# A change to a kernel

A Trainium2 kernel in raw Bass. Each change is traced through the code before it is run; then its result is given, and at the end why.

## The inputs

The reference program's inputs, by name, type and shape:

~~~text
x: float32 [3125, 128]
src: int32 [100000]
dst: int32 [100000]
edge_type_200: int32 [100000]
edge_weight1: float32 [100000, 1]
L0_gnn_V1: float32 [8, 128, 128]
L0_gnn_comp1: float32 [200, 8]
L0_gnn_loop1: float32 [128, 128]
L0_gnn_bias1: float32 [128]
L0_gnn_V2: float32 [8, 128, 128]
L0_gnn_comp2: float32 [200, 8]
L0_gnn_loop2: float32 [128, 128]
L0_gnn_bias2: float32 [128]
L1_gnn_W1: float32 [128, 128]
L1_gnn_b1: float32 [128]
L1_gnn_W2: float32 [128, 128]
L1_gnn_b2: float32 [128]
~~~

## The kernel

This version passes the check below. Parts that the changes do not touch are left out, as marked.

~~~python
from contextlib import ExitStack
import concourse.bass as bass
import numpy as np
from concourse import mybir
ALU = mybir.AluOpType
ACT = mybir.ActivationFunctionType
AX = mybir.AxisListType
F32, F16, BF16, I32, U8 = mybir.dt.float32, mybir.dt.float16, mybir.dt.bfloat16, mybir.dt.int32, mybir.dt.uint8
P = 128
N, D, E, R, NB = 3125, 128, 100000, 200, 8
GROUPS = -(-N // P)
LAST_ROWS = N - (GROUPS - 1) * P
TILES = 784
GATHERED = -(-E // P)
RAW = 7
XG = 5
QUAD = 4
QUADS = -(-GROUPS // QUAD)
PASS = 7
PASSES = 3
LAST_BLOCKS = GROUPS - PASSES * PASS
FIRST_EARLY = 10
STATIC = FIRST_EARLY + QUADS - 1
UNIT_AT = {(STATIC + i, 2): QUADS - 1 + i for i in range(6)}
UNIT_AT.update({at: QUADS + 5 + i for i, at in enumerate(((22, 1), (22, 2), (22, 3), (23, 0), (23, 1), (23, 2), (23, 3), (24, 0), (24, 1)))})
UNITS = PASSES * QUADS
# ... lines 27 to 33 stand in the diff
CHUNKS = TILES // CHUNK
CPG = 4
NODES = P // CPG
SRC_BLOCKS = GROUPS
TW = 7
MAX_AT = NODES - 1
CN = MAX_AT + TW
MARGIN = CN + 2
ZW = MARGIN + P + CN + 1
KEYS = SRC_BLOCKS * TW
HALF = CHUNK // 2
HALVES = CHUNKS * 2
HALF_MAX_AT = 13
HN = HALF_MAX_AT + TW
PE_ROW = CHUNK + 2
HALF_ROW = HALF + 1
PICK_HALVES = ((0, 13), (13, 12))
PICK_SIXTHS = (((0, 5), (5, 9), (9, 13)), ((13, 17), (17, 21), (21, 25)))
PICKED = 22 * CPG
SOURCES = 4
SPLIT_GROUPS = 5
FIRST_PICK, END_PICK = CPG + 1, CHUNKS - 2
COEF_RING = 8
ET = 8
ET_CHUNKS = TILES // ET
RH = R // 2
TYPE_ROWS, TYPE_COLS = 125, E // 125
PAD_DST = 4000
EPS = 1e-5
def after(eng, sem, value):
    if isinstance(value, int) and value <= 0:
        return
    eng.wait_ge(sem, value)
def quad_slabs(q):
    return min(QUAD, GROUPS - q * QUAD) if isinstance(q, int) else QUAD
def is_group(g, number):
    return isinstance(g, int) and g == number
class Chain:
    def __init__(self, eng, sem, base=0):
        self.eng, self.sem, self.at, self.count = eng, sem, base, 0
    def link(self, ins):
        self.at, self.count = self.at + 1, self.count + 1
        ins.then_inc(self.sem, 1)
        self.eng.wait_ge(self.sem, self.at)
def semaphore(nc, t, ctx, name):
    if t.second_branch and t.numbers:
        return ctx.enter_context(nc.semaphore(name, num=t.numbers.pop()))
    made = ctx.enter_context(nc.semaphore(name))
    if t.first_branch:
        t.numbers.append(made.num)
    return made
def flat(ap):
    return ap.rearrange("p a b -> p (a b)")
def one(ap, g):
    if isinstance(g, int):
        return ap[:, g, :]
    return ap[:, bass.ds(g, 1), :].rearrange("p a b -> p (a b)")
def prepare(nc, io, t):
    x, src, dst, norm = io["x"], io["src"], io["dst"], io["edge_weight1"]
    with ExitStack() as ctx:
        sb = lambda n, s, d: ctx.enter_context(nc.sbuf_tensor("pre_" + n, s, d))
        sem = lambda n: ctx.enter_context(nc.semaphore("pre_" + n))
        raw_src, raw_dst = sb("raw_src", [P, RAW, P], I32), sb("raw_dst", [P, RAW, P], I32)
        raw_norm = sb("raw_norm", [P, RAW, P], F32)
        src_f, dst_f = sb("src_f", [P, RAW, P], F32), sb("dst_f", [P, RAW, P], F32)
        stats, mv = sb("stats", [P, GROUPS, 6], F32), sb("mv", [P, GROUPS, 2], F32)
        rstd, shift = sb("rstd", [P, GROUPS], F32), sb("shift", [P, GROUPS], F32)
        t_max, t_min = sb("t_max", [P, RAW], F32), sb("t_min", [P, RAW], F32)
        diag = [sb(f"diag{i}", [P, RAW, P], F32) for i in range(2)]
        lowest, highest = sb("lowest", [P, TILES], F32), sb("highest", [1, TILES], F32)
        n0, start = sb("window_lo", [P, TILES], F32), sb("chunk_lo", [P, CHUNKS + 2], F32)
        half_lo, half_copy = sb("half_lo", [P, HALVES + 4], F32), sb("half_copy", [1, CHUNKS + 2, 2, 2], F32)
        at_f, edge_f, copy_f = sb("at_f", [1, TILES], F32), sb("edge_f", [1, CHUNKS], F32), sb("copy_f", [1, CHUNKS + 2, 2], F32)
        half_at, half_edge = sb("half_at", [1, CHUNKS, HALF], F32), sb("half_edge", [1, CHUNKS], F32)
        copy_base, nodes32 = sb("copy_base", [1, GROUPS, CPG, 2], F32), sb("nodes32", [1, GROUPS, CPG], F32)
        wrong, bad = sb("wrong", [1, 2 * TILES + 9 * CHUNKS], F32), sb("bad", [1, 1], F32)
        ia, fa = sb("ia", [P, TILES], I32), sb("fa", [P, TILES], F32)
        comp = sb("comp", [RH, 2, 2 * NB], F32)
        rest = sb("rest", [RH, 2, 2 * NB], F32)
        raw_type, type_byte = sb("raw_type", [TYPE_ROWS, TYPE_COLS], I32), sb("type_byte", [TYPE_ROWS, TYPE_COLS], U8)
# ... lines 114 to 189 left out
        def _(pool):
# ... lines 191 to 225 left out
            for i in range(FIRST_TILES):
# ... lines 227 to 414 left out
    def __init__(self, nc, t, ctx, name, layer, whole=True):
        self.nc, self.t, self.layer, self.in_chunks = nc, t, layer, not whole
# ... lines 417 to 534 left out
def relational_layer(nc, io, t, layer, rows_in, rows_out):
    name = f"rel{layer}"
    with ExitStack() as ctx:
# ... lines 538 to 588 left out
                body(g, g % 2)
            ends = (FIRST_EARLY, STATIC) if layer else (GROUPS - 3,)
            for begin, end in zip((4,) + ends, ends):
                loop[0] = begin
                with eng.Fori(begin // 2, end // 2) as pair:
                    for parity in range(2):
                        body(pair * 2 + parity, parity)
            for g in range(ends[-1], GROUPS):
                body(g, g % 2)
        def chunks_of(g):
            return CHUNKS - (GROUPS - 1) * CPG if is_group(g, GROUPS - 1) else CPG
        def makes(g, j):
            return layer == 0 and not (isinstance(g, int) and g * CPG + j + AHEAD >= ET_CHUNKS)
        loop = [0]
        def unit_of(g, j):
            if layer == 0:
                return None
            if isinstance(g, int):
                return UNIT_AT.get((g, j))
            return g - FIRST_EARLY if loop[0] == FIRST_EARLY and j == 2 else None
        def blocks_of(u):
            first = u // QUADS * PASS if isinstance(u, int) else 0
            return first, first + PASS
        def bank(b, n):
            return b[:, 0:n * CN].rearrange("p (a n) -> p a n", n=CN)
        def half_bank(b):
            return b[:, 0:SRC_BLOCKS * HN].rearrange("p (a n) -> p a n", n=HN)
        def first_picks(c):
            return isinstance(c, int) and FIRST_PICK <= c < END_PICK and c % 2 == 1
        def number(g, j):
            return 2 * g - 2 + j // 2
        def gathers(s, late=False):
            return CHUNK if late else CHUNK - (1 if layer == 1 else s % 2)
        def landings(half, s, late=False):
            if layer == 1 and late:
                return PICKED // 2 * (gathers(s) * 16) + (half - PICKED // 2) * (CHUNK * 16)
            if layer == 0 and s % 2 == 1:
                return half * (CHUNK * 16) if isinstance(half, int) and half < 3 else half * (gathers(s) * 16) + 2 * 16
            return half * (gathers(s) * 16)
        @block.gpsimd
        def _(pool):
            g_ = nc.gpsimd
            def stage(which, c):
                n = (2, 2, 4)[which] * CHUNK
                g_.tensor_copy(idx[which][:, :], t.idx[:, bass.ds(c * CHUNK, n)]).then_inc(idx_ready, 1)
            def half_way(c):
                if layer == 0:
                    hold(pool, co.product_done, c)
                else:
                    hold(pool, picked, 2 * c - 10 if not (isinstance(c, int) and 2 * c - 10 > 2 * PICKED) else 2 * PICKED)
            def chunk(m, s, is_end=False, late=False):
                c = m * SLOTS_RING + s
                hold(pool, edges_done, c - (SLOTS_RING - 1))
                landed = (ring_even, ring_odd)[s % 2]
                hold(pool, landed, landings(m * (SLOTS_RING // 2) + s // 2, s, late))
                if s in (0, 2, 4):
                    hold(pool, idx_ready, m * 3 + (s // 2 - 2))
                if not is_end and s in (0, 2, 6):
                    stage({0: 1, 2: 2, 6: 0}[s], c + 2)
                which, start = (s // 2, s % 2) if s < 4 else (2, s - 4)
                for i in range(gathers(s, late)):
                    if isinstance(c, int) and c * CHUNK + i >= GATHERED:
                        break
                    if i == HALF:
                        half_way(c)
                    n = start * CHUNK + i
                    g_.indirect_dma_start(ring[:, s * CHUNK + i, :], None, rows_in,
                                          bass.IndirectOffsetOnAxis(ap=idx[which][:, n:n + 1], axis=0)).then_inc(landed, 16)
            def ahead_of(c, h):
                if layer == 0:
                    begun = {(5, 0): 1, (5, 1): 3, (6, 0): 5, (6, 1): 6, (7, 0): 7, (7, 1): 8}
                    hold(pool, co.product_done, begun.get((c, h), 0))
                elif c == 3:
                    hold(pool, split_done, 4 + h)
                elif c >= 4 and h == 1:
                    hold(pool, picked, 2 * c - 4)
                elif c >= 4:
                    hold(pool, picked if c == 4 else edges_done, 2 if c == 4 else c - 4)
            for c in range(FIRST_TILES // CHUNK if layer == 0 else 0, SLOTS_RING):
                landed = (ring_even, ring_odd)[c % 2]
                hold(pool, landed, landings(c // 2, c))
                if c == SLOTS_RING - 2:
                    stage(0, SLOTS_RING)
                for i in range(c * CHUNK, c * CHUNK + gathers(c)):
                    if i % HALF == 0:
                        ahead_of(c, i // HALF % 2)
                    g_.indirect_dma_start(ring[:, i, :], None, rows_in, bass.IndirectOffsetOnAxis(ap=t.idx[:, i:i + 1], axis=0))\
                      .then_inc(landed, 16)
            rounds = CHUNKS // SLOTS_RING
            with pool.Fori(1, PICKED // SLOTS_RING if layer else rounds) as m:
                for s in range(SLOTS_RING):
                    chunk(m, s)
            if layer == 1:
                for s in range(SLOTS_RING):
                    chunk(PICKED // SLOTS_RING, s, late=True)
            for s in range(CHUNKS % SLOTS_RING):
                chunk(rounds, s, is_end=True, late=layer == 1)
        if layer == 0:
            @block.sync
            def _(sp):
                for m in range(AHEAD):
                    co.load(sp, m, m % 4)
                def load_sources(g, j):
                    k, s = number(g + 1, j), j // 2
                    after(sp, pick_ready, 2 * k - 2)
                    rows = io["src"].rearrange("(a n) -> a n", a=1)
                    sp.dma_start(src_row[s][:, :], rows[:, bass.ds((g * CPG + (CPG + j)) * (CHUNK * P) + (CHUNK - 1) * P, P)].to_broadcast([P, P]))\
                      .then_inc(src_in[s], 16)
                def store_slab(q, parity):
                    sp.dma_start(t.A_dram[bass.ds(q, 1), :, :].rearrange("a p (b n) -> (a p) b n", n=P),
                                 A[parity][:, :, MARGIN:MARGIN + P]).then_inc(a_out, 16)
                def group(g, parity):
                    for j in range(chunks_of(g)):
                        if makes(g, j):
                            co.load(sp, g * CPG + (j + AHEAD), (j + AHEAD) % 4)
                        if j % 2 == 1 and not (isinstance(g, int) and not first_picks((g + 1) * CPG + j)):
                            load_sources(g, j)
                        if j == 1 and not is_group(g, 0):
                            sp.wait_ge(a_kept, (g * CPG + 1) * 2)
                            store_slab(g - 1, 1 - parity)
                groups(sp, group)
                sp.wait_ge(a_kept, HALVES)
                store_slab(GROUPS - 1, (GROUPS - 1) % 2)
                sp.wait_ge(a_out, 16 * GROUPS)
        else:
            @block.sync
            def _(sp):
                def load_sources(k, s):
                    after(sp, pick_ready, 2 * (k - (SOURCES - 1)))
                    rows = io["src"].rearrange("(a n) -> a n", a=1)
                    sp.dma_start(src_row[s][:, :], rows[:, bass.ds(k * (CHUNK * P) + (CHUNK - 1) * P, P)].to_broadcast([P, P]))\
                      .then_inc(src_in[s], 16)
                def load_early(u, s):
                    b0, b1 = blocks_of(u)
                    q = u % QUADS if isinstance(u, int) else u
                    n = quad_slabs(q)
                    sp.wait_ge(early_done, u - 1 + EARLY_BIAS)
                    sp.dma_start(t.early_slots[s][:, 0:n, :, :].rearrange("p n b d -> p n (b d)"),
                                 t.A_dram[bass.ds(q * QUAD, n), :, b0 * P:b1 * P].rearrange("n p d -> p n d")).then_inc(early_in[s], 16)
                    if b0 == 0:
                        sp.wait_ge(early_kept, u + EARLY_BIAS)
                        sp.dma_start(root_row[:, 0:n * P], t.root_dram[bass.ds(q * QUAD, n), :].rearrange("(a n) d -> a (n d)", a=1).to_broadcast([P, n * P]))\
                          .then_inc(row_in, 16)
                def group(g, parity):
                    for j in range(chunks_of(g)):
                        c = g * CPG + j
                        if not (isinstance(c, int) and c + (SOURCES - 1) >= PICKED):
                            load_sources(c + (SOURCES - 1), (j + SOURCES - 1) % SOURCES)
                        own = unit_of(g, 2) if j == 0 else None
                        if own is not None and not (isinstance(own, int) and own > 2 * QUADS - 3):
                            load_early(own, parity)
                        here = unit_of(g, j)
                        if isinstance(here, int) and 2 * QUADS - 4 < here < UNITS - 1:
                            load_early(here + 1, (here + 1) % 2)
                for k in range(SOURCES - 1):
                    load_sources(k, k)
                sp.wait_ge(roots_kept, 1)
                sp.dma_start(t.root_dram[:, :], roots_t).then_inc(roots_out, 16)
                sp.wait_ge(roots_out, 16)
                groups(sp, group)
                for q in range(2):
                    sp.wait_ge(early_done, UNITS - 1 + q + EARLY_BIAS)
                    s = (UNITS + q) % 2
                    sp.dma_start(t.early_slots[s][:, :, 0:LAST_BLOCKS, :].rearrange("p n b d -> p n (b d)"),
                                 t.A_dram[q * QUAD:(q + 1) * QUAD, :, PASSES * PASS * P:].rearrange("n p d -> p n d")).then_inc(t.last_in[q], 16)
        @block.vector
        def _(dve):
# ... lines 756 to 903 left out
        def _(pe):
# ... lines 905 to 950 left out
            def sum_edges(g, c, j, at):
# ... lines 952 to 956 left out
                pe.wait_ge((ring_even, ring_odd)[s], landings(g * (CPG // 2) + (j // 2 + 1), j, late) - 16 * max(0, gathers(j, late) - n))
# ... lines 958 to 1350 left out
        self.layer = 1 if last else 0
# ... lines 1352 to 1722 left out
~~~

## The check

Each version is built for the chip and then run in the instruction-level simulator with its race detector on. The run must end, and the outputs must be finite and agree with the reference within bounds. A version can fail by a data race, a semaphore race, a deadlock, NaN or inf, wrong values, a read of memory that it has not written, or a refusal by the build. The simulator fills memory that was never written with NaN and refuses most reads of bytes that still belong to an earlier tile.

## Change 1, to the kernel above

~~~diff
--- before.py
+++ after.py
@@ -27,7 +27,7 @@
 EARLY_BIAS = 2
 SLOTS = 5
 CARRIED_SLABS, FIRST_CARRIED, CARRIED_BLOCKS = 2, 16, 24
-FIRST_TILES = 32
+FIRST_TILES = 16
 CHUNK = 8
 SLOTS_RING = 8
 RING = SLOTS_RING * CHUNK
~~~

### Trace

1. The diff has one hunk: `FIRST_TILES` goes from 32 to 16. Two printed uses read it. One is `for i in range(FIRST_TILES):` in `prepare`'s gpsimd block. The other is `for c in range(FIRST_TILES // CHUNK if layer == 0 else 0, SLOTS_RING)` in the gpsimd block of `relational_layer`. Touched are the `ring` slots of tiles 16 to 31, `t.idx` columns 16 to 31, and the semaphores `ring_even` and `ring_odd`. `landings` and `gathers` are not altered, and no shape changes.

2. Which tiles are issued where? The body of the `prepare` loop is left out. The layer-0 loop starts at chunk `FIRST_TILES // CHUNK`, which was 32 // 8 = 4 and is now 16 // 8 = 2. Chunks below that start must come from elsewhere, and the count of trips in `prepare` matches them: 32 tiles before, 16 now. Chunks 2 and 3 thus move into the layer loop.

3. How many gathers does a moved chunk make? The inner loop is `for i in range(c * CHUNK, c * CHUNK + gathers(c))`, and `gathers` returns `CHUNK - (1 if layer == 1 else s % 2)` when not late.
 - For c=2 that is 8, tiles 16 to 23.
 - For c=3 it is 7, tiles 24 to 30. Tile 31 falls out. Under the old constant it was inside `range(32)`.

4. Does the accounting know of this? For odd s in layer 0, `landings` returns `half * (CHUNK * 16)` when half < 3, otherwise `half * (gathers(s) * 16) + 2 * 16`. Its constants can be tested against the old schedule, with chunks 1 and 3 full and chunk 5 short.
 - After chunk 1: 128, and the formula gives 1 * 128.
 - After chunks 1 and 3: 256, and the formula gives 2 * 128.
 - After chunks 1, 3 and 5: 256 + 112 = 368, and the formula gives 3 * 112 + 32 = 368.
 The fit is exact, and it confirms that the left-out loop issued full chunks 1 and 3 on `ring_odd`. The `2 * 16` is the one extra gather of each of two full odd chunks.

5. New schedule on `ring_odd`: chunk 1 full gives 8 * 16 = 128. Chunk 3 gives 7 * 16 = 112. The total before chunk 5 is 240.

6. The Pool queue by hand in the layer loop:
 - c=2: `hold(pool, landed, landings(1, 2))` asks `ring_even` for 128; chunk 0 gives 128 and it passes. `ahead_of` uses `begun.get((2, h), 0)`, so 0. Eight gathers are issued.
 - c=3: `landings(1, 3)` is 128 on `ring_odd`, which chunk 1 meets. `ahead_of` again asks 0. Seven gathers are issued.
 - c=4: `landings(2, 4)` is 256 on `ring_even`; chunks 0 and 2 give 256 and it passes. Eight gathers are issued.
 - c=5: `landings(2, 5)` is 2 * 128 = 256 on `ring_odd`, against 240 from every gather issued so far.
 Can another increment supply the 16 missing? The printed increments of `ring_odd` are the `.then_inc(landed, 16)` of gathers on this same queue, and the next of them follows this hold. SWDGE posts the full 16 per DMA and no more, as the Trainium skill's DMA page says, so 240 stays 240. Pool stands still.

7. Might `hold` drop the wait? Its body is left out. The PE side gives an independent check: `pe.wait_ge((ring_even, ring_odd)[s], landings(g * (CPG // 2) + (j // 2 + 1), j, late) - 16 * max(0, gathers(j, late) - n))`. For chunk 3 (g=0, j=3) this is `landings(2, 3)` = 256, less 16 * max(0, 7 - n). For n of 7 or more the demand is 256, again over 240. If Pool did go on, chunk 5's completions could fill that count, and tile 31 would be read from a slot no gather wrote. That path depends on the hold vanishing.

8. Is tile 31 supplied by the pick path instead? `FIRST_PICK` is CPG + 1 = 5, and `first_picks(c)` needs c >= 5, so chunk 3 is not picked. Its last tile has no visible source, a second fault in the same place.

9. Operands of the moved gathers: `t.idx[:, i:i + 1]` for i from 16 to 30 and `ring[:, i, :]` lie in the same ranges that the old schedule used. How the `t.idx` writes are ordered with them is in left-out lines. No new space is taken.

10. Weighing: the unseen idx order could at most be a possible race, and tile 31's missing data would be met only past the blocked wait. The `ring_odd` shortfall of 16 at chunk 5 holds on every schedule: Pool waits for 256 with 240 available, and the PE's wait for the last of chunk 3 cannot be met either. The forecast is a hang in layer 0.

Verdict before the run: it deadlocks (chance of passing: 3 in 100).

### Result

The version deadlocked.

~~~text
DeadlockException: Deadlock detected!
simulate(): machine quiescent with 6 timeline(s) still parked — deadlock:
  Core 0: PL waits for an instruction of its own.
  The program has branches, so an instruction said to be still to come may never run.
  Core 0: PL is stuck at I-575 (EventSemaphore, just before kernel.py:675): ring_odd (Sem101) is 240 and must be >= 256. PL I-580 (DMACopy, kernel.py:675) would add 16, but comes 3 instructions after this wait, on the same engine; 47 more instructions would add to it.
  Core 0: ACT is stuck at I-8534 (EventSemaphore, just before kernel.py:1136): rel0_z_done (Sem157) is 3 and must be >= 4. PE I-3075 (Matmult, kernel.py:1048) would add 1, but comes 16 instructions after I-3043, where PE is stuck; 30 more instructions would add to it.
  Core 0: PE is stuck at I-3043 (EventSemaphore, just before kernel.py:1048): ring_odd (Sem101) is 240 and must be >= 256. PL I-580 (DMACopy, kernel.py:675) would add 16, but comes 3 instructions after I-575, where PL is stuck; 47 more instructions would add to it.
  Core 0: SP is stuck at I-1076 (DMACopy, kernel.py:698): rel0_a_kept (Sem164) is 8 and must be >= 10. ACT I-8575 (Activation, kernel.py:1128) would add 1, but comes 15 instructions after I-8534, where ACT is stuck; 59 more instructions would add to it.
  Core 0: DVE is stuck at I-1477 (TensorTensor, kernel.py:772): rel0_m_free (Sem162) is 4 and must be >= 5. PE I-3127 (Matmult, kernel.py:940) would add 1, but comes 27 instructions after I-3043, where PE is stuck; 29 more instructions would add to it.
~~~

## Trying a fix

Steps 3 to 5 found this fault. Pool I-575 is chunk 5's hold: `ring_odd` is 240 against 256 because chunk 3 issues 7 gathers. PE I-3043 lacks the same 16. The repair must supply tile 31's gather in layer 0, which also gives step 8's missing data.

~~~diff
--- before.py
+++ after.py
@@ -670,5 +670,5 @@
                 if c == SLOTS_RING - 2:
                     stage(0, SLOTS_RING)
-                for i in range(c * CHUNK, c * CHUNK + gathers(c)):
+                for i in range(c * CHUNK, c * CHUNK + gathers(c, layer == 0 and c < FIRST_PICK)):
                     if i % HALF == 0:
                         ahead_of(c, i // HALF % 2)
~~~

Chunk 3 now issues 8 gathers, so `ring_odd` reaches 128 + 128 = 256 before chunk 5 and 368 before chunk 7, as `landings` expects. Tile 31 is written. Chunks 5 and 7 and layer 1 keep 7 gathers. The remaining risk is in left-out lines: an ordering of `t.idx`, or a PE count that relied on chunk 3 having landed before the layer. Later chunks already use such counts, so a pass is likely. Chance of passing: 87 in 100.

The patched version passed the check.

The pass confirms that the eighth gather of chunk 3 lets layer 0 end with right values; it was not run on a chip. The patch cures the fault: tile 31 is gathered, and chunks 2 and 3 stay in the layer loop, so nothing of the change is given up. "Layer 1 keep 7 gathers" holds in the patched loop; `gathers(s, late=True)` gives 8 in later rounds. That the count of chunk 3's landings could be taken inside the layer was open, and the check raised nothing.

## Why change 1 failed

The rule is arithmetic from the code: a wait whose missing increments all come later in its own queue cannot end. Before the change the layer-0 loop began at chunk 4, so its rule of one gather fewer for odd slots never met chunk 3, which `landings` counts as full. A chip would hang too, since each SWDGE DMA adds exactly its 16 and Pool issues in program order.

The trace in hindsight. The forecast was right, and steps 3 to 6 decided it. Step 4 inferred the left-out `prepare` loop from the fit of its three totals; the 240 in the message agrees for chunk 1, while a full chunk 3 in the old loop still rests on the fit. Step 7's doubt whether `hold` drops the wait is settled: it was emitted, and PE parks on the demand computed there. Step 8's second fault, the ungathered tile 31, is not in the patched version, whose chunk 3 runs to tile 31; reading its empty slot was not run. Step 9's doubt about the order of the `t.idx` writes rested on left-out lines; the patched version passed the race check.

To carry over. When a constant moves work from one loop to another that issues a different number of DMAs per chunk, recount the semaphore total before each wait against the formula that the waits use, and check that every item is still issued.
